# A change to a kernel

A Trainium2 kernel in Tile. Each change is traced through the code before it is run; then its result is given, and at the end why.

## The inputs

From the reference program:

~~~python
kernel_name = 'mk_macaron_d2_jaxref_r8_47e290'
~~~

The reference program's inputs, by name, type and shape:

~~~text
L0_attn_x: float32 [2, 1024, 128]
L0_attn_W_qkv: float32 [384, 128]
L0_attn_b_qkv: float32 [384]
L0_ffn_Win: float32 [128, 64]
L0_ffn_bin_: float32 [64]
L0_ffn_W1: float32 [64, 16]
L0_ffn_b1: float32 [64, 16]
L0_ffn_W2: float32 [64, 16]
L0_ffn_b2: float32 [64]
L0_ffn_Wout: float32 [64, 128]
L0_ffn_bout: float32 [128]
L1_attn_Wi_f: float32 [772, 128]
L1_attn_conv_w_f: float32 [512, 1, 4]
L1_attn_conv_b_f: float32 [512]
L1_attn_dt_bias_f: float32 [4]
L1_attn_A_log_f: float32 [4]
L1_attn_D_f: float32 [4]
L1_attn_norm_w_f: float32 [256]
L1_attn_Wo_f: float32 [128, 256]
L1_attn_Wi_b: float32 [772, 128]
L1_attn_conv_w_b: float32 [512, 1, 4]
L1_attn_conv_b_b: float32 [512]
L1_attn_dt_bias_b: float32 [4]
L1_attn_A_log_b: float32 [4]
L1_attn_D_b: float32 [4]
L1_attn_norm_w_b: float32 [256]
L1_attn_Wo_b: float32 [128, 256]
L1_ffn_gate_w: float32 [8, 128]
L1_ffn_w1: float32 [8, 128, 448]
L1_ffn_w2: float32 [8, 448, 128]
L1_ffn_w3: float32 [8, 128, 448]
~~~

## The kernel

This version passes the check below. Parts that the changes do not touch are left out, as marked.

~~~python
import heapq
import math
from contextlib import ExitStack
from itertools import chain
import numpy as np
import concourse.bass as bass
import concourse.tile as tile
from concourse import mybir
F32 = mybir.dt.float32
F32R = mybir.dt.float32r
I32 = mybir.dt.int32
AF = mybir.ActivationFunctionType
ALU = mybir.AluOpType
AX = mybir.AxisListType
PSUM = bass.MemoryType.PSUM
DRAM = bass.MemoryType.DRAM
B, T, D = 2, 1024, 128
NB = T // 128
E, CAP = 8, 320
NSLOT = E * CAP
FBS = (128, 128, 128, 64)
YB = 107
EPS = 1e-5
SCALE = 1.0 / math.sqrt(8.0)
BOUND = 40.0
S1, S2, S3, S4, S5 = (0.0, 1.0), (0.0, 1.0), (0.0, 1.0), (0.0, 1.5), (0.0, 1.0)
LG = (0, 1, 1)
MP = (0, 0)
BB = dict(A="0", C="1", Q="0", T="2", R="2", Z="3", Y="4", M="567", X="567")
BC = dict(A="0", C="15", Q="6", T="0", R="2", Z="3", Y="47")
BD = dict(A="0", C="1", Q="0", T="2", R="2", Z="3", Y="4", M="567", X="567")
BE = dict(A="01", M="234567", X="234567")
def _bc(ap, shape):
    return ap.broadcast_to(shape)
def _drive(main, *others):
    streams = (main,) + others
    heap = [(t, i) for i, (t, _, _) in enumerate(streams)]
    heapq.heapify(heap)
    while heap:
        t, i = heapq.heappop(heap)
        _, c, g = streams[i]
        for d in g:
            heapq.heappush(heap, (t + c * d, i))
            break
        else:
            if i == 0:
                return
class Net:
    def __init__(self, ctx, tc, I, out, stages=6):
        self.tc, self.nc, self.I, self.out, self.stages = tc, tc.nc, I, out, stages
        ec = ctx.enter_context
        pool = lambda st, name, **k: st.enter_context(tc.tile_pool(name=name, bufs=1, reuse_waits="tile", **k))
        self.cst = ec(tc.tile_pool(name="cst", bufs=1))
        self.sm = ec(tc.tile_pool(name="sm", bufs=2))
        self.dr = ec(tc.tile_pool(name="dr", bufs=1, space=DRAM))
        self.wp = pool(ctx, "wp")
        k4 = pool(ctx, "k4")
        A = ExitStack()
        self.big = pool(A, "att")
        with ExitStack() as S:
            self.ps, self.k4 = pool(S, "psA", space=PSUM), pool(S, "k4A")
            self.phase(13, False, A="012", B="34567")
            self.setup()
            if stages > 1:
                self.attw()
            self.run(self.start(0))
            if stages == 1:
                self.run(self.start(1))
        self.k4 = k4
        if stages > 1:
            self.md = self.big2 = pool(A, "att2")
            with ExitStack() as S:
                self.ps = pool(S, "psB", space=PSUM)
                self.phase(7, True, A="0", B="0")
                self.prep(0, 0)
                self.guard(0)
                self.attn(0, self.start(1))
                self.prep(1, 0)
                self.guard(1)
                self.attn(1, self.early())
        A.close()
        P = ExitStack()
        self.ps = pool(P, "psC", space=PSUM)
        self.phase(7, False, A="0", B="1", M="4567", X="23")
        self.big, self.mw, self.md = pool(ctx, "rest"), pool(ctx, "mw"), pool(ctx, "mdB")
        if stages > 3:
            self.moew()
        self.lnact = True
        pre = self.moe_pre if stages > 3 else None
        if stages < 6:
            if stages > 2:
                self.run(self.ffn0(1, pre))
            self.tail()
            P.close()
            return
        banks = lambda **k: setattr(self, "banks", k)
        g1 = self.ffn0(1, pre)
        _drive((S1[0], S1[1], self.moe(0)), (0, 1, g1))
        self.run(g1)
        banks(**BB)
        self.lgpool = LG[0]
        self.mambaw()
        self.mulpool = MP[0]
        m0, m1 = self.mamba(0, pre), self.mamba(1, pre)
        _drive((S2[0], S2[1], self.moe(1)), (0, 1, m0))
        banks(**BC)
        self.lgpool = LG[1]
        _drive((0, 1, m0), (S3[0], S3[1], m1))
        banks(**BD)
        self.lgpool = LG[2]
        f0, f1 = (chain(self.moe(b), self.gather(b), self.store(b)) for b in range(B))
        _drive((0, 1, m1), (S4[0], S4[1], f0))
        banks(**BE)
        _drive((0, 1, f1), (S5[0], S5[1], f0))
        P.close()
    def tail(self):
        self.banks = BB
        if self.stages > 3:
            self.run(chain(self.moe(0), self.moe(1)))
        if self.stages > 4:
            self.mambaw()
        for b in range(B):
            if self.stages > 4:
                self.run(self.mamba(b))
            elif self.stages > 3:
                self.run(self.gather(b))
            self.run(self.store(b))
    def store(self, b):
        for i in range(NB):
            self.nc.sync.dma_start(self.out[b, i * 128 : (i + 1) * 128, :], self.x[b][:, i, :])
            yield 0.2
    def early(self):
        if self.stages > 2:
            yield from self.ffn0(0, self.moe_pre if self.stages > 3 else None)
    def phase(self, nt4, shadow, **banks):
        self.nt4, self.shadow, self.banks, self.turn = nt4, shadow, banks, {}
        self.lnact = self.mulpool = self.lgpool = False
    @staticmethod
    def run(gen):
        for _ in gen:
            pass
    def start(self, b):
        yield from self.ffn0(b)
        if self.stages > 1:
            yield from self.qkv(b)
    def pt(self, tag, shape, name):
        q = self.banks[tag]
        k = self.turn[q] = self.turn.get(q, -1) + 1
        return self.ps.tile(shape, F32, name=name, tag="p" + q[k % len(q)], bufs=1)
    def pA(self, shape, name):
        return self.pt("A", shape, name)
    def pB(self, shape, name):
        return self.pt("B", shape, name)
    def t4(self, shape, name, dt=F32):
        return self.k4.tile(shape, dt, name=name, tag="t4", bufs=self.nt4)
    def t1(self, shape, name, bufs, dt=F32, tag=None):
        return self.md.tile(shape, dt, name=name, tag=tag or name, bufs=bufs)
    def ts(self, shape, name, dt=F32):
        n = math.prod(shape[1:])
        tag = "ts1" if n == 1 else "ts16" if n <= 16 else "ts"
        return self.sm.tile(shape, dt, name=name, tag=tag, bufs={"ts1": 16, "ts16": 20, "ts": 18}[tag])
    def ctile(self, name, shape, dt=F32):
        return self.cst.tile(shape, dt, name=name, tag=name)
    def cload(self, name, q=None, pool=None):
        ap = self.I[name]
        t = (pool or self.cst).tile(list(ap.shape), F32, name="c_" + name, tag="c_" + name)
        (q or self.nc.sync).dma_start(t, ap)
        return t
    def setup(self):
        nc, I = self.nc, self.I
        self.x, self.rt, self.lnout, self.lnh, self.ms, self.xc, self.cnt, self.sc = [], {}, {}, {}, {}, {}, {}, {}
        for b in range(B):
            t = self.ctile(f"x{b}", [128, NB, D])
            for n in range(2):
                nc.sync.dma_start(
                    t[:, n * 4 : n * 4 + 4, :], I["x"][b, n * 512 : (n + 1) * 512].rearrange("(i p) d -> p i d", p=128)
                )
            self.x.append(t)
        c = self.cload("consts", nc.scalar)
        self.ident = c[:, 0:128]
# ... lines 181 to 191 left out
        fpk = self.wp.tile([128, 4, D], F32, name="fpk", tag="W2")
# ... lines 193 to 201 left out
        self.V = self.wp.tile([128, 8, D], F32, name="V", tag="W4")
# ... lines 203 to 222 left out
        self.Xd = [self.dr.tile([NSLOT, D], F32, name=f"Xd{b}", tag=f"Xd{b}") for b in range(B)]
        self.Yd = [self.dr.tile([NSLOT, D], F32, name=f"Yd{b}", tag=f"Yd{b}") for b in range(B)]
# ... lines 225 to 230 left out
        self.gate = self.cload("gate", nc.scalar)
    def mambaw(self):
        nc, I = self.nc, self.I
        self.wz = self.wp.tile([128, 512], F32, name="wz", tag="W2")
        nc.sync.dma_start(self.wz, I["wz"])
        nc.gpsimd.tensor_scalar(self.wz, self.wz, 0.5, 0.0, ALU.mult, ALU.add)
        self.wx = self.wp.tile([128, 2, 4, 128], F32, name="wx", tag="W4")
# ... lines 238 to 248 left out
        hb = self.mw.tile([128, 2, 8], F32, name="hb", tag="hb")
        nc.sync.dma_start(hb, I["headp"].partition_broadcast(128))
        self.dtb = hb[:, 0, :]
        self.Abc = self.mw.tile([128, 8], F32, name="Abc", tag="Abc")
# ... lines 253 to 255 left out
        self.Dg = self.mw.tile([128, 4, 128], F32, name="Dg", tag="Dg")
        for j in range(4):
            nc.gpsimd.tensor_scalar(self.Dg[:, j, :], self.ident, dc[:, j : j + 1], 0.0, ALU.mult, ALU.add)
        kr = self.mw.tile([128, 256], F32R, name="kr", tag="kr")
        kc = self.t4([128, 256], "kc")
        nc.sync.dma_start(kc, I["kmask"])
        nc.vector.tensor_copy(kr, kc)
        self.Kr = (kr[:, 0:128], kr[:, 128:256])
    def ln(self, b, h):
        nc = self.nc
        x = self.x[b]
        if self.lnh.get(b) is None:
            small = lambda name, w, n: self.sm.tile([128, NB] + w, F32, name=name, tag=name, bufs=n)
            self.lnh[b] = small("st", [6], 2), small("mv", [2], 3), small("ve", [], 3), small("rs", [], 3), small("nm", [], 3)
            self.lnout[b] = self.t4([128, NB, D], "xn"), self.t4([128, T], "xT")
            st, mv, ve, rs, nm = self.lnh[b]
        else:
            st, mv, ve, rs, nm = self.lnh[b]
            self.lnh[b] = None
        xn, xT = self.lnout[b]
        q = slice(h * 4, h * 4 + 4)
        for i in range(h * 4, h * 4 + 4):
            nc.vector.bn_stats(st[:, i, :], x[:, i, :])
            nc.vector.bn_aggr(mv[:, i, :], st[:, i, :])
        nc.vector.tensor_scalar(ve[:, q], mv[:, q, 1], EPS, None, ALU.add)
        nc.gpsimd.tensor_tensor(rs[:, q], ve[:, q], self.nhalf[:, q], ALU.pow)
        nc.vector.scalar_tensor_tensor(nm[:, q], mv[:, q, 0], -1.0, rs[:, q], ALU.mult, ALU.mult)
        for i in range(h * 4, h * 4 + 4):
            if not self.shadow and (i % 2 or self.lnact):
                nc.scalar.activation(xn[:, i, :], x[:, i, :], AF.Identity, bias=nm[:, i : i + 1], scale=rs[:, i : i + 1])
            else:
                nc.vector.tensor_scalar(xn[:, i, :], x[:, i, :], rs[:, i : i + 1], nm[:, i : i + 1], ALU.mult, ALU.add)
        pt = self.pA([128, 512], "pt")
        for i in range(4):
            nc.tensor.transpose(pt[:, i * 128 : (i + 1) * 128], xn[:, h * 4 + i, :], self.ident)
        (nc.scalar.copy if h == 0 and not self.shadow else nc.vector.tensor_copy)(xT[:, h * 512 : (h + 1) * 512], pt)
    def proj(self, w, xT, n, ps=None):
        if ps is None:
            ps = self.pB([128, 512], "proj")
        self.nc.tensor.matmul(ps, w, xT[:, n * 512 : (n + 1) * 512], start=True, stop=True)
        return ps
    def ffn0(self, b, then=None):
        nc = self.nc
        fb = self.fbias[1 if self.shadow else 0]
        for n in range(2):
            self.ln(b, n)
            xs = self.x[b][:, n * 4 : n * 4 + 4, :]
            nc.gpsimd.tensor_tensor(xs, xs, _bc(fb.unsqueeze(1), [128, 4, D]), ALU.add)
            yield 3.0
        xn, xT = self.lnout[b]
        x = self.x[b].rearrange("p i d -> p (i d)")
        for n in range(2):
            ps = self.proj(self.win2, xT, n)
            sg = self.t4([128, 2, 512], "sg")
            s2 = sg[:, 0]
            if self.shadow:
                nc.vector.tensor_scalar(s2, ps, self.bin2, None, ALU.add)
                g = sg[:, 1]
                rr = self.t4([128, 2, 512], "rr")
                for j in range(8):
                    rj = rr[:, j % 2]
                    nc.vector.tensor_scalar(rj, s2, self.w1c[:, j : j + 1], self.nb1[:, j : j + 1], ALU.mult, ALU.max)
                    if j == 0:
                        nc.vector.tensor_scalar(g, rj, self.w2c[:, 0:1], None, ALU.mult)
                    else:
                        nc.vector.scalar_tensor_tensor(g, rj, self.w2c[:, j : j + 1], g, ALU.mult, ALU.add)
                po = self.pB([128, 4, D], "po")
                for i in range(4):
                    nc.tensor.matmul(po[:, i, :], g[:, i * 128 : (i + 1) * 128], self.wo2h, start=True, stop=True)
            else:
                nc.scalar.activation(s2, ps, AF.Identity, bias=self.bin2)
                r = []
                for j in range(8):
                    if j % 2 == 0:
                        rr = self.t4([128, 2, 512], "r")
                    w = self.w1c[:, j : j + 1]
                    rj = rr[:, j % 2]
                    if j in self.jmax:
                        nc.vector.tensor_scalar(rj, s2, w, self.nb1[:, j : j + 1], ALU.mult, ALU.max)
                    else:
                        nc.scalar.activation(rj, s2, AF.Relu, bias=self.b1c[:, j : j + 1], scale=w)
                    r.append(rj)
                po = self.pB([128, 4, D], "po")
                for i in range(4):
                    for j in range(8):
                        nc.tensor.matmul(
                            po[:, i, :], r[j][:, i * 128 : (i + 1) * 128], self.V[:, j, :], start=(j == 0), stop=(j == 7)
                        )
            xs = x[:, n * 512 : (n + 1) * 512]
            nc.vector.tensor_add(xs, xs, po.rearrange("p i d -> p (i d)"))
            yield 8.0
            if then:
                yield from then(b, n)
    def attw(self):
        nc = self.nc
        self.wqkv = self.cload("wqkv", nc.scalar, self.big)
        self.bqk = self.cload("bqk", nc.scalar, self.big)
        self.bv = self.big.tile([128, D], F32, name="bv", tag="bv")
        nc.scalar.dma_start(self.bv, self.I["bv"].partition_broadcast(128))
        self.cs = self.cload("rope", nc.sync, self.big)
        qk = self.big.tile([128, 3, T], F32R, name="qk", tag="qk")
        self.qS, self.kst = [qk[:, 0, :], qk[:, 1, :]], qk[:, 2, :]
        nc.gpsimd.memset(qk[:, 0:2, :].bitcast(F32), 0.0)
        nc.gpsimd.memset(qk[:, 2, :].bitcast(F32), 1.0)
        self.vaug = [self.big.tile([128, NB, 168], F32, name=f"va{b}", tag=f"va{b}") for b in range(B)]
        for va in self.vaug:
            nc.gpsimd.memset(va, 0.0)
            nc.vector.memset(va[:, :, 0:144].rearrange("p k (h c) -> p k h c", c=9)[:, :, :, 8:9], 1.0)
        self.shift = [self.dr.tile([32, T], F32, name=f"shift{b}", tag=f"shift{b}") for b in range(B)]
        row = self.t4([32, T], "row")
        nc.vector.memset(row, 0.0)
        for b in range(B):
            nc.sync.dma_start(self.shift[b], row)
        self.split = [[] for _ in range(B)]
        self.flag()
    def flag(self):
        nc = self.nc
        sq = self.t4([128, 2, 128], "sq")
        wq = self.wqkv[:, 0:4, :].rearrange("p (a c) m -> p a c m", c=2)[:, :, 0, :]
        nc.vector.tensor_mul(sq, wq, wq)
# ... lines 376 to 386 left out
        fl = self.sm.tile([1, 1], I32, name="fl", tag="fl", bufs=1)
        nc.vector.tensor_scalar(fl, bm, (BOUND / (SCALE * (D + 1))) ** 2, None, ALU.is_gt)
        self.rv = nc.values_load(fl[0:1, 0:1], min_val=0, max_val=1)
    def qkv(self, b):
# ... lines 391 to 394 left out
        xn, xT = self.lnout[b]
        for t in range(2):
# ... lines 397 to 406 left out
            hi, lo = (self.big.tile([128, T], F32R, name="hl", tag="hl", bufs=8) for _ in range(2))
# ... lines 408 to 426 left out
    def guard(self, b):
        nc, tc = self.nc, self.tc
        with tc.If(self.rv > 0):
            if True:
                q, k = (self.t4([128, T], "rot") for _ in range(2))
                for r, (hi, lo) in zip((q, k), self.split[b]):
                    nc.vector.tensor_add(r, hi, lo)
                mxq = self.t1([128, 16, NB], "mxq", 1)
                qm = self.t4([128, T], "qm")
                for h in range(16):
                    nc.vector.tensor_scalar(qm, q, self.headm[:, h : h + 1], None, ALU.mult)
                    for i in range(NB):
                        mh = self.ts([128, 2], "mh")
                        for n in range(2):
                            ps = self.proj(qm[:, i * 128 : (i + 1) * 128], k, n)
                            nc.vector.tensor_reduce(mh[:, n : n + 1], ps, AX.X, ALU.max)
                        nc.vector.tensor_max(mxq[:, h, i : i + 1], mh[:, 0:1], mh[:, 1:2])
                pm = self.pA([128, 128], "pm")
                nc.tensor.transpose(pm, mxq.rearrange("p h i -> p (h i)"), self.ident)
                sh = self.t1([128, 128], "sh", 1)
                nc.vector.tensor_scalar(sh, pm, -1.0, None, ALU.mult)
                shh = self.t1([128, 128], "shh", 1, F32R)
                shl = self.t1([128, 128], "shl", 1, F32R)
                nc.vector.tensor_copy(shh, sh)
                nc.vector.tensor_sub(shl, sh, shh.bitcast(F32))
                for h in range(16):
                    for t, s in enumerate((shh, shl)):
                        nc.sync.dma_start(
                            self.shift[b][2 * h + t, :].rearrange("(i q) -> i q", q=128),
                            s.bitcast(F32)[h * NB : (h + 1) * NB, :],
                        )
    def prep(self, b, hg):
        nc = self.nc
        qhl, khl = self.split[b]
        qS, kst = self.qS[hg % 2], self.kst
        src = slice(hg * 32, hg * 32 + 32)
        for t, (iq, ik) in enumerate(((0, 0), (0, 1), (1, 0))):
            dst = slice(t * 32, t * 32 + 32)
            nc.sync.dma_start(kst.bitcast(F32)[dst, :], khl[ik][src, :])
            nc.sync.dma_start(qS.bitcast(F32)[dst, :], qhl[iq][src, :])
        kS = self.big2.tile([128, 4, T], F32R, name="kS", tag="kS", bufs=2)
        for h in range(4):
            nc.gpsimd.tensor_scalar(kS[:, h, :], kst.bitcast(F32), self.hsel[:, h : h + 1], 1.0, ALU.mult, ALU.mult)
        self.ready = qS, kS
    def shifts(self, b, hg):
        self.nc.sync.dma_start(self.ready[0].bitcast(F32)[96:104, :], self.shift[b][hg * 8 : hg * 8 + 8, :])
        return self.ready
    def attn(self, b, side):
        nc, tc = self.nc, self.tc
        va = self.vaug[b]
        S = {0: self.shifts(b, 0)}
        U = [(hg, n, kb) for hg in range(4) for n in range(2) for kb in range(NB)]
        P, av = {}, {}
        def scores(u):
            hg, n, kb = U[u]
            qS, kS = S[hg]
            P[u] = self.big2.tile([128, 4, 512], F32, name="P", tag="P", bufs=2)
            for pr in range(2):
                sc = self.ps.tile([128, 2, 512], F32, name="sc", tag="p2", bufs=3)
# ... lines 486 to 494 left out
        def values(u):
            hg, n, kb = U[u]
            if kb == 0:
                av[hg, n] = self.ps.tile([128, 512], F32, name="av", tag="av", bufs=1)
# ... lines 499 to 513 left out
        def finish(u):
            hg, n, kb = U[u]
            avs = av.pop((hg, n))
            pT = self.ps.tile([128, 2, 512], F32, name="pT", tag="p2", bufs=3)
# ... lines 518 to 520 left out
            rin = self.sm.tile([128, 4, 4, 1], F32, name="rin", tag="rin", bufs=2)
# ... lines 522 to 527 left out
        with tc.manual_schedule(engines={mybir.EngineType.PE, mybir.EngineType.Activation}):
            for u in range(len(U) + 2):
                if u < len(U):
# ... lines 531 to 534 left out
                    scores(u)
                if 0 <= u - 1 < len(U):
                    values(u - 1)
                if u >= 2 and U[u - 2][2] == NB - 1:
                    finish(u - 2)
        with tc.high_priority(offset=tc.cur_priority - p0):
            self.run(side)
    def moew(self):
        nc = self.nc
        self.w13h, self.w13l = [], []
        self.w2 = self.big.tile([128, E, 4, D], F32, name="w2", tag="w2")
        nc.sync.dma_start(self.w2[:, :, 0:3, :], self.I["w2a"])
        for q in range(2):
            nc.sync.dma_start(self.w2[64 * q : 64 * q + 64, q::2, 3, :], self.I["w2b"][:, q::2])
        for e in range(E):
            t = self.big.tile([128, 2, 896], F32R, name="w13", tag=f"w13{e}")
            h, l = t[:, 0], t[:, 1]
            for k, (c0, c1) in enumerate(((0, 256), (256, 512), (512, 704), (704, 896))):
                raw = self.t1([128, c1 - c0], "raw", 6, tag="u")
                nc.sync.dma_start(raw, self.I["w13"][:, e, c0:c1])
                hk, lk = h[:, c0:c1], l[:, c0:c1]
                nc.scalar.activation(hk, raw, AF.Copy, scale=0.5 if k % 2 == 0 else 1.0)
                if k % 2 == 0:
                    nc.vector.scalar_tensor_tensor(lk, raw, 0.5, hk.bitcast(F32), ALU.mult, ALU.subtract)
                else:
                    nc.vector.tensor_sub(lk, raw, hk.bitcast(F32))
            self.w13h.append(h), self.w13l.append(l)
    def route(self, b, h):
        nc = self.nc
        xT = self.lnout[b][1]
        sh3 = [128, 4, E]
        pl = self.pA(sh3, "pl")
        for i in range(4):
            c = h * 4 + i
            nc.tensor.matmul(pl[:, i, :], xT[:, c * 128 : (c + 1) * 128], self.gate, start=True, stop=True)
        st = lambda name, shape=sh3, dt=F32: self.ts(shape, name, dt)
        mx = st("lmx", [128, 4, 1])
        nc.vector.tensor_reduce(mx, pl, AX.X, ALU.max)
        lg = st("lg")
        nc.vector.tensor_tensor(lg, pl, _bc(mx, sh3), ALU.subtract)
        ex = st("ex")
        nc.scalar.activation(ex, lg, AF.Exp)
        sme = st("sme", [128, 4, 1])
        nc.vector.tensor_reduce(sme, ex, AX.X, ALU.add)
        nc.vector.reciprocal(sme, sme)
        p = st("p")
        nc.vector.tensor_tensor(p, ex, _bc(sme, sh3), ALU.mult)
        desc = self.desc.rearrange("p (i e) -> p i e", e=E)
        ohs, ms = [], []
        cur = p
        for k in range(2):
            m = st(f"m{k}", [128, 4, 1])
            nc.vector.tensor_reduce(m, cur, AX.X, ALU.max)
            eq = st(f"eq{k}")
            nc.vector.tensor_tensor(eq, cur, _bc(m, sh3), ALU.is_equal)
            nc.vector.tensor_mul(eq, eq, desc)
            mm = st(f"mm{k}", [128, 4, 1])
            nc.vector.tensor_reduce(mm, eq, AX.X, ALU.max)
            oh = st(f"oh{k}")
            nc.vector.tensor_tensor(oh, eq, _bc(mm, sh3), ALU.is_equal)
            ohs.append(oh), ms.append(m)
            if k == 0:
                cur = st("p2")
                nc.vector.scalar_tensor_tensor(cur, oh, -2.0, p, ALU.mult, ALU.add)
        small = lambda name, w, dt=F32, n=2: self.sm.tile([128] + w, dt, name=name, tag=name, bufs=n)
        if h == 0:
            self.rt[b] = small("ix", [2, NB], I32), small("ixg", [2, NB], I32), small("wk", [2, NB])
            self.cnt[b] = small("cnt", [E, 4])
        ix, ixg, wk = self.rt[b]
        M = st("M", [128, E, 4])
        nc.vector.tensor_add(M.rearrange("p e i -> p i e"), ohs[0], ohs[1])
        Mf = M.rearrange("p e i -> p (e i)")
        inc = self.cnt[b] if h == 0 else st("inc", [128, E, 4])
        nc.vector.tensor_tensor_scan(inc.rearrange("p e i -> p (e i)"), self.scanm, Mf, 0.0, ALU.mult, ALU.add)
        pp = self.pA([128, E * 4], "pp")
        nc.tensor.matmul(pp, self.Um1, Mf, start=True, stop=False)
        if h == 1:
            tot = st("tot", [128, E, 4])
            nc.vector.tensor_tensor(tot, inc, _bc(self.cnt[b][:, :, 3:4], [128, E, 4]), ALU.add)
            inc = tot
        nc.tensor.matmul(pp, self.ones, inc.rearrange("p e i -> p (e i)"), start=False, stop=True)
        big = st("big", [128, E * 4])
        nc.vector.tensor_scalar(big, pp, CAP + 0.5, 1e6, ALU.is_gt, ALU.mult)
        v = st("v", [128, E * 4])
        nc.vector.tensor_add(v, pp, self.soff)
        nc.vector.tensor_add(v, v, big)
        vv = v.rearrange("p (e i) -> p i e", i=4)
        q = slice(h * 4, h * 4 + 4)
        d = st("d", [128, 2, 4])
        for k in range(2):
            t = st(f"t{k}")
            nc.vector.tensor_mul(t, ohs[k], vv)
            nc.vector.tensor_reduce(d[:, k], t, AX.X, ALU.add)
        nc.vector.tensor_copy(ix[:, :, q], d)
        dg = st("dg", [128, 2, 4])
        nc.vector.tensor_scalar(dg, d, float(NSLOT - 1), None, ALU.min)
        nc.vector.tensor_copy(ixg[:, :, q], dg)
        nc.vector.tensor_scalar(d, d, float(NSLOT), 0.5, ALU.is_lt, ALU.mult)
        for k in range(2):
            nc.vector.tensor_mul(wk[:, k, q], d[:, k], ms[k].rearrange("p i o -> p (i o)"))
    def moe_pre(self, b, h):
        nc, tc = self.nc, self.tc
        self.ln(b, h)
        yield 3.0
        self.route(b, h)
        yield 4.0
        xn = self.lnout[b][0]
        ix = self.rt[b][0]
        if h == 0:
            self.sc[b] = []
        for i in range(h * 4, h * 4 + 4):
            for k in range(2):
                ins = nc.gpsimd.indirect_dma_start(
                    out=self.Xd[b],
                    out_offset=bass.IndirectOffsetOnAxis(ap=ix[:, k, i : i + 1], axis=0),
                    in_=xn[:, i, :],
                    in_offset=None,
                    bounds_check=NSLOT - 1,
                    oob_is_err=False,
                )
                for q in self.sc[b]:
                    tc.declare_no_dep(ins.ins, q.ins, reason="the rows of a scatter are disjoint")
                self.sc[b].append(ins)
            yield 2.2
    def moe(self, b):
# ... lines 660 to 662 left out
        def mm(ps, e, c0, n=128):
            w = slice(c0, c0 + n)
            wh, wl, (xh, xl) = self.w13h[e], self.w13l[e], xs[e]
            nc.tensor.matmul(ps, wh[:, w], xh, start=True, stop=False)
            nc.tensor.matmul(ps, wh[:, w], xl, start=False, stop=False)
            nc.tensor.matmul(ps, wl[:, w], xh, start=False, stop=True)
        def gated(p1, p3, tag, bufs, pool):
            th = self.t1([128, CAP], "th", 2)
            nc.scalar.activation(th, p1, AF.Tanh)
            u = self.t1([128, CAP], tag, bufs)
            nc.vector.scalar_tensor_tensor(u, th, 1.0, p3, ALU.add, ALU.mult)
            if pool:
                h1 = self.t1([128, CAP], "h1", 1)
                nc.scalar.copy(h1, p1)
                nc.gpsimd.tensor_mul(u, u, h1)
            else:
                nc.vector.tensor_mul(u, u, p1)
            return u
        def block(e, f):
            p1, p3 = self.pt("M", [128, CAP], "ph1"), self.pt("M", [128, CAP], "ph3")
            mm(p1, e, (0, 128, 512)[f])
            mm(p3, e, (256, 384, 704)[f])
            gs.setdefault(e, []).append(gated(p1, p3, "u", 6, f == 1 and self.mulpool))
        def tail(e):
            p1, p3 = self.pt("M", [128, CAP], "ph1"), self.pt("M", [128, CAP], "ph3")
            for p, c0 in ((p1, 640), (p3, 832)):
                mm(p, e + 1, c0 - 64)
                mm(p[0:64, :], e, c0, 64)
            gs[e, "t"] = gated(p1, p3, "ut", 2, False)
# ... lines 692 to 716 left out
        yield 4.0
    def gather(self, b, blocks=range(NB)):
        nc = self.nc
        Yd = self.Yd[b]
        ix, ixg, wk = self.rt[b]
        for i in blocks:
            for k in range(2):
                yg = self.t1([128, D], "yg", 3)
                nc.gpsimd.indirect_dma_start(
                    out=yg,
                    out_offset=None,
                    in_=Yd,
                    in_offset=bass.IndirectOffsetOnAxis(ap=ixg[:, k, i : i + 1], axis=0),
                    bounds_check=NSLOT - 1,
                    oob_is_err=False,
                )
                xi = self.x[b][:, i, :]
                nc.vector.scalar_tensor_tensor(xi, yg, wk[:, k, i : i + 1], xi, ALU.mult, ALU.add)
            yield 2.2
# ... lines 736 to 751 left out
    def yout(self, b, e, gs):
        nc = self.nc
        Yd = self.Yd[b]
        py = self.pt("X", [YB, 3, D], "py")
        for j in range(3):
            s0 = min(j * YB, CAP - YB)
            sl = slice(s0, s0 + YB)
            for f in range(3):
                nc.tensor.matmul(py[:, j, :], gs[e][f][:, sl], self.w2[:, e, f, :], start=(f == 0), stop=False)
            r0 = 64 * (e % 2)
            nc.tensor.matmul(
                py[:, j, :],
                gs[e - e % 2, "t"][r0 : r0 + 64, sl],
                self.w2[r0 : r0 + 64, e, 3, :],
                start=False,
                stop=True,
                tile_position=(r0, 0),
            )
        y = self.t1([YB, 3, D], "y", 2)
        nc.scalar.copy(y, py)
        r0 = e * CAP
        nc.sync.dma_start(Yd[r0 : r0 + 2 * YB, :].rearrange("(j p) d -> p j d", p=YB), y[:, 0:2, :])
        nc.sync.dma_start(Yd[r0 + 2 * YB : r0 + CAP, :], y[3 * YB - CAP :, 2, :])
    def conv(self, d, qt, xT):
        nc = self.nc
        W = T // 4
        cc = self.t4([128, 4, W], "cc")
        t0 = qt * W
        edge = qt == (0 if d == 0 else 3)
        w0, wn = (t0, W) if edge else (t0 - 3 if d == 0 else t0, W + 3)
        o0 = t0 - w0
        for j in range(4):
            ps = self.pt("C", [128, wn], "pcv")
            nc.tensor.matmul(ps, self.wx[:, d, j, :], xT[:, w0 : w0 + wn], start=True, stop=True)
            c = cc[:, j, :]
            cw = self.convw[:, d, j]
            nc.scalar.activation(c, ps[:, o0 : o0 + W], AF.Identity, bias=self.convb[:, d, j], scale=cw[:, 3:4])
            for k in range(3):
                s = 3 - k
                if not edge:
                    o, i_ = c, ps[:, 3 - s : 3 - s + W] if d == 0 else ps[:, s : s + W]
                elif d == 0:
                    o, i_ = c[:, s:], ps[:, : W - s]
                else:
                    o, i_ = c[:, : W - s], ps[:, s:W]
                nc.vector.scalar_tensor_tensor(o, i_, cw[:, k : k + 1], o, ALU.mult, ALU.add)
            if j % 2:
                th = self.t1([128, 2, W], "cth", 1)
                c = cc[:, j - 1 : j + 1, :]
                nc.scalar.activation(th, c, AF.Tanh)
                nc.vector.scalar_tensor_tensor(c, th, 1.0, c, ALU.add, ALU.mult)
        return cc
    def steps(self, b, n):
        nc, sm = self.nc, self.sm
        xT = self.lnout[b][1]
        sh = [128, NB, 8]
        mt = lambda name, shape, dt=F32: sm.tile(shape, dt, name=name, tag=name, bufs=2)
        if self.ms.get(b) is None:
            self.ms[b] = mt("dt", sh), mt("dAs", [128, NB, 2, 8]), mt("ee", [128, 3, 2, NB, 4])
        dt, dAs, ee = self.ms[b]
        if True:
            hh = [128, 4, 8]
            dA, dAr = self.ts(hh, "dA"), self.ts(hh, "dAr", F32R)
            k = slice(n * 4, n * 4 + 4)
            pd = self.pA(hh, "pd")
            for i in range(4):
                c = n * 4 + i
                nc.tensor.matmul(pd[:, i, :], xT[:, c * 128 : (c + 1) * 128], self.wdt, start=True, stop=True)
            v = self.ts(hh, "dv")
            nc.vector.tensor_tensor(v, pd, _bc(self.dtb.unsqueeze(1), hh), ALU.add)
            a = self.ts(hh, "da")
            nc.vector.scalar_tensor_tensor(a, v, -1.0, v, ALU.mult, ALU.max)
            e = self.ts(hh, "de")
            nc.scalar.activation(e, a, AF.Exp, scale=-1.0)
            z = self.ts(hh, "dz")
            nc.vector.tensor_scalar(z, e, 2.0, None, ALU.add)
            nc.vector.reciprocal(z, z)
            nc.vector.tensor_mul(z, z, e)
            w = self.ts(hh, "dw")
            nc.vector.tensor_mul(w, z, z)
            q = self.ts(hh, "dq")
            nc.vector.tensor_scalar(q, w, 2.0 / 15.0, None, ALU.mult)
            for m in (13, 11, 9, 7, 5, 3):
                nc.vector.scalar_tensor_tensor(q, q, 2.0 / m, w, ALU.add, ALU.mult)
            nc.vector.scalar_tensor_tensor(q, q, 2.0, z, ALU.add, ALU.mult)
            nc.vector.scalar_tensor_tensor(dt[:, k], v, 0.0, q, ALU.max, ALU.add)
            nc.vector.tensor_tensor(dA, dt[:, k], _bc(self.Abc.unsqueeze(1), hh), ALU.mult)
            nc.vector.tensor_copy(dAr, dA)
            nc.gpsimd.tensor_copy(dAs[:, k, 0, :], dAr.bitcast(F32))
            nc.vector.tensor_sub(dAs[:, k, 1, :], dA, dAr.bitcast(F32))
            pc = self.pA([128, 3, 2, 4, 4], "pc")
            for d in range(2):
                r = dA[:, :, 4 * d : 4 * d + 4]
                nc.tensor.matmul(pc[:, 0, d], self.Ule if d == 0 else self.Lge, r, start=True, stop=True)
                nc.tensor.matmul(pc[:, 1, d], self.Kr[d].bitcast(F32), r, start=True, stop=True)
                nc.tensor.matmul(pc[:, 2, d], self.ones, r, start=True, stop=True)
            for j in range(3):
                nc.scalar.activation(ee[:, j, :, k, :], pc[:, j], AF.Exp)
            for d in range(2):
                nc.vector.tensor_mul(ee[:, 1, d, k], ee[:, 1, d, k], dt[:, k, 4 * d : 4 * d + 4])
    def mamba_head(self, b, h):
        yield from self.gather(b, range(h * 4 + 3, h * 4 - 1, -1))
        self.ln(b, h)
        yield 3.0
        self.steps(b, h)
        yield 3.0
    def mamba(self, b, then=None):
        nc = self.nc
        self.ms[b] = None
        yield from self.mamba_head(b, 1)
        xT = self.lnout[b][1]
        dt, dAs, ee = self.ms[b]
        xc = [{}, {}]
        s4 = [128, 4, 64]
        H = [None, None]
        A, Bs = {}, {}
        def ch(i, d):
            return i if d == 0 else NB - 1 - i
        def part_a(i, d):
            ci = ch(i, d)
            x0, x1, Bc, Cc = (xc[d][ci // 2][:, j, (ci % 2) * 128 : (ci % 2 + 1) * 128] for j in range(4))
            pt = self.pt("Q", [128, 512], "ptm")
            for j, s in enumerate((x0, x1, Bc)):
                nc.tensor.transpose(pt[:, j * 128 : (j + 1) * 128], s, self.ident)
            nc.tensor.matmul(pt[:, 384:512], Bc, Cc, start=True, stop=True)
            xb = self.t1([128, 384], "xb", 3)
            nc.scalar.copy(xb, pt[:, 0:384])
            msk = self.Ule if d == 0 else self.Lge
            Gm = self.t1([128, 1, 128], "Gm", 2)
            nc.vector.tensor_mul(Gm[:, 0, :], pt[:, 384:512], msk)
            rds, four = [], [128, 4, 128]
            for q in range(2):
                rd = self.t1(four, "rd", 3, F32R)
                a = dAs[:, ci, q, 4 * d : 4 * d + 4]
                nc.gpsimd.tensor_tensor(rd, _bc(msk.unsqueeze(1), four), _bc(a.unsqueeze(2), four), ALU.mult)
                rds.append(rd)
            pD = self.pt("R", [128, 512], "pD")
            for q in range(2):
                nc.tensor.matmul(pD, self.Kr[d], rds[q].rearrange("p h t -> p (h t)"), start=(q == 0), stop=(q == 1))
            L = self.t1([128, 4, 128], "L", 3)
# ... lines 892 to 901 left out
        def part_b(i, d):
            ci = ch(i, d)
            L, xb, xdt, xde, x0, x1, Cc = A.pop((i, d))
            fl = lambda t: t.rearrange("p h c -> p (h c)")
            bch = lambda ap: _bc(ap.unsqueeze(2), s4)
            pz = self.pt("Z", [128, 2, 256], "pzh")
            nc.tensor.matmul(pz[:, 0], xT[:, ci * 128 : (ci + 1) * 128], self.wz[:, d * 256 : (d + 1) * 256], start=True, stop=True)
            zs = self.t1([128, 256], "zs", 2)
            nc.scalar.activation(zs, pz[:, 0], AF.Tanh)
            nc.vector.scalar_tensor_tensor(zs, zs, 1.0, pz[:, 0], ALU.add, ALU.mult)
            py = self.pt("Y", [128, 2, 4, 64], "pym")
            for j, xj in enumerate((x0, x1)):
                nc.tensor.matmul(py[:, 0, 2 * j : 2 * j + 2, :], xj, self.Dg[:, 2 * d + j, :], start=(j == 0), stop=False)
            for h in range(4):
                nc.tensor.matmul(py[:, 0, h, :], L[:, h, :], xdt[:, h, :], start=False, stop=(h == 3))
            y = self.t1(s4, "ym", 3)
            if i > 0:
                nc.tensor.matmul(fl(py[:, 1]), Cc, fl(H[d]), start=True, stop=True)
                nc.vector.tensor_tensor(y, py[:, 1], bch(ee[:, 0, d, ci]), ALU.mult)
                nc.vector.tensor_add(y, y, py[:, 0])
            else:
                nc.scalar.copy(y, py[:, 0])
            if i < NB - 1:
                nc.tensor.matmul(pz[:, 1], xb[:, 256:384], fl(xde), start=True, stop=True)
                Hn = self.t1(s4, f"H{b}", 2)
                if i == 0:
                    nc.vector.tensor_copy(fl(Hn), pz[:, 1])
                else:
                    nc.gpsimd.tensor_tensor(Hn, H[d], bch(ee[:, 2, d, ci]), ALU.mult)
                    nc.vector.tensor_add(fl(Hn), fl(Hn), pz[:, 1])
                H[d] = Hn
            yf = fl(y)
            nc.vector.tensor_mul(yf, yf, zs)
            ss = self.ts([128, 1], "ss")
            nc.scalar.activation(fl(py[:, 0]), yf, AF.Square, accum_out=ss)
            rs = self.ts([128, 1], "rsm")
            nc.vector.tensor_scalar(ss, ss, 4.0 / 256.0, 4.0 * EPS, ALU.mult, ALU.add)
            nc.gpsimd.tensor_tensor(rs, ss, self.nhalf[:, 0:1], ALU.pow)
            Bs[i, d] = yf, rs
        def part_c(i, d):
            ci = ch(i, d)
            yf, rs = Bs.pop((i, d))
            pT = self.pt("T", [128, 3, 128], "pTm")
            for j in range(2):
                nc.tensor.transpose(pT[:, j, :], yf[:, j * 128 : (j + 1) * 128], self.ident)
            yT = self.t1([128, 2, 128], "yT", 2)
            nc.scalar.copy(yT, pT[:, 0:2, :])
            for j in range(2):
                nc.tensor.matmul(pT[:, 2, :], yT[:, j, :], self.wo[:, d, j, :], start=(j == 0), stop=(j == 1))
            xi = self.x[b][:, ci, :]
            nc.vector.scalar_tensor_tensor(xi, pT[:, 2, :], rs, xi, ALU.mult, ALU.add)
        S = [(i, d) for d in (1, 0) for i in range(NB)]
        def cv(k):
            i, d = S[k]
            q = ch(i, d) // 2
            xc[d][q] = self.conv(d, q, xT)
        cv(0)
        yield 5.0
        for k in range(len(S) + 2):
            if 0 <= k - 2:
                part_c(*S[k - 2])
                yield 1.0
                i, d = S[k - 2]
                if d == 0 and i % 4 == 3 and then:
                    yield from then(b, i // 4)
            if 0 <= k - 1 < len(S):
                part_b(*S[k - 1])
                yield 2.0
            if k < len(S):
                part_a(*S[k])
                yield 2.0
            if k == 1:
                yield from self.mamba_head(b, 0)
            if k % 2 == 1 and k + 1 < len(S):
                cv(k + 1)
                yield 5.0
# ... lines 978 to 995 left out
def _rope():
    f = np.float32
    freqs = (f(1.0) / np.power(f(10000.0), np.arange(0, 8, 2, dtype=f) / f(8))).astype(f)
    ang = (np.arange(T, dtype=f)[:, None] * freqs[None, :]).astype(f)
    cos, sin = np.cos(ang).astype(f), np.sin(ang).astype(f)
    ch = np.arange(128)
    i = (ch % 8) // 2
    c = cos[:, i].T
    s = sin[:, i].T * np.where(ch % 2 == 0, f(-1), f(1))[:, None]
    return np.stack([c, s], 1).astype(f)
def _arrays(inp):
    g = {k: np.asarray(v) for k, v in inp.items()}
    A = {}
# ... lines 1009 to 1028 left out
    W, bb = g["L0_attn_W_qkv"], g["L0_attn_b_qkv"]
# ... lines 1030 to 1056 left out
def build(nc, arrays, stages=6):
    I = {
        k: nc.dram_tensor(f"in_{k}_dram", v.shape, mybir.dt.from_np(v.dtype), kind="ExternalInput").ap()
        for k, v in arrays.items()
    }
    out = nc.dram_tensor("out_0_dram", (B, T, D), F32, kind="ExternalOutput").ap()
    with tile.TileContext(nc, schedule_with_timeline_sim=True) as tc, ExitStack() as ctx:
        Net(ctx, tc, I, out, stages)
def kernel(**inputs):
    import concourse.bacc as bacc
    from concourse.bass_utils import run_bass_kernel_spmd
    A = _arrays(inputs)
    nc = bacc.Bacc("TRN2", target_bir_lowering=False, num_devices=1)
    build(nc, A)
    r = run_bass_kernel_spmd(nc, [{f"in_{k}_dram": v for k, v in A.items()}], core_ids=[0])
    return r.results[0]["out_0_dram"]
~~~

## The check

Each version is built for the chip and then run in the instruction-level simulator with its race detector on. The run must end, and the outputs must be finite and agree with the reference within bounds. A version can fail by a data race, a semaphore race, a deadlock, NaN or inf, wrong values, a read of memory that it has not written, or a refusal by the build. The simulator fills memory that was never written with NaN and refuses most reads of bytes that still belong to an earlier tile. Tile gives a tile its slot at its first write; tiles of one tag take their slots in the order in which the code first writes them, while other ready work may be reordered; a deadlock over slots is found when the kernel is built.

## Change 1, to the kernel above

~~~diff
--- before.py
+++ after.py
@@ -26,6 +26,8 @@
 S1, S2, S3, S4, S5 = (0.0, 1.0), (0.0, 1.0), (0.0, 1.0), (0.0, 1.5), (0.0, 1.0)
 LG = (0, 1, 1)
 MP = (0, 0)
+Y = (3.0, 3.0, 3.0)
+SLOTS = dict(t="6", r="01", sg="23", xnt="4", xTt="5", xn1="6", xnp="6", xT0="4", xT1="5", xn0="6", cc0="01", cc1="23")
 BB = dict(A="0", C="1", Q="0", T="2", R="2", Z="3", Y="4", M="567", X="567")
 BC = dict(A="0", C="15", Q="6", T="0", R="2", Z="3", Y="47")
 BD = dict(A="0", C="1", Q="0", T="2", R="2", Z="3", Y="4", M="567", X="567")
@@ -59,7 +61,7 @@
         self.big = pool(A, "att")
         with ExitStack() as S:
             self.ps, self.k4 = pool(S, "psA", space=PSUM), pool(S, "k4A")
-            self.phase(13, False, A="012", B="34567")
+            self.phase(dict(t="0123456789abc"), False, A="012", B="34567")
             self.setup()
             if stages > 1:
                 self.attw()
@@ -71,7 +73,7 @@
             self.md = self.big2 = pool(A, "att2")
             with ExitStack() as S:
                 self.ps = pool(S, "psB", space=PSUM)
-                self.phase(7, True, A="0", B="0")
+                self.phase(dict(t="0123456"), True, A="0", B="0")
                 self.prep(0, 0)
                 self.guard(0)
                 self.attn(0, self.start(1))
@@ -81,7 +83,7 @@
         A.close()
         P = ExitStack()
         self.ps = pool(P, "psC", space=PSUM)
-        self.phase(7, False, A="0", B="1", M="4567", X="23")
+        self.phase(SLOTS, False, A="0", B="1", M="4567", X="23")
         self.big, self.mw, self.md = pool(ctx, "rest"), pool(ctx, "mw"), pool(ctx, "mdB")
         if stages > 3:
             self.moew()
@@ -132,8 +134,8 @@
     def early(self):
         if self.stages > 2:
             yield from self.ffn0(0, self.moe_pre if self.stages > 3 else None)
-    def phase(self, nt4, shadow, **banks):
-        self.nt4, self.shadow, self.banks, self.turn = nt4, shadow, banks, {}
+    def phase(self, slots, shadow, **banks):
+        self.slots, self.shadow, self.banks, self.turn = slots, shadow, banks, {}
         self.lnact = self.mulpool = self.lgpool = False
     @staticmethod
     def run(gen):
@@ -151,14 +153,16 @@
         return self.pt("A", shape, name)
     def pB(self, shape, name):
         return self.pt("B", shape, name)
-    def t4(self, shape, name, dt=F32):
-        return self.k4.tile(shape, dt, name=name, tag="t4", bufs=self.nt4)
+    def t4(self, shape, name, role="t"):
+        q = self.slots.get(role, self.slots["t"])
+        k = self.turn["s" + q] = self.turn.get("s" + q, -1) + 1
+        return self.k4.tile(shape, F32, name=name, tag="s" + q[k % len(q)], bufs=1)
     def t1(self, shape, name, bufs, dt=F32, tag=None):
         return self.md.tile(shape, dt, name=name, tag=tag or name, bufs=bufs)
-    def ts(self, shape, name, dt=F32):
+    def ts(self, shape, name, b=0, dt=F32):
         n = math.prod(shape[1:])
-        tag = "ts1" if n == 1 else "ts16" if n <= 16 else "ts"
-        return self.sm.tile(shape, dt, name=name, tag=tag, bufs={"ts1": 16, "ts16": 20, "ts": 18}[tag])
+        tag, bufs = ("ts1", 8) if n == 1 else ("ts16", 10) if n <= 16 else ("ts", 14)
+        return self.sm.tile(shape, dt, name=name, tag=f"{tag}{b}", bufs=bufs)
     def ctile(self, name, shape, dt=F32):
         return self.cst.tile(shape, dt, name=name, tag=name)
     def cload(self, name, q=None, pool=None):
@@ -261,13 +265,14 @@
         nc.sync.dma_start(kc, I["kmask"])
         nc.vector.tensor_copy(kr, kc)
         self.Kr = (kr[:, 0:128], kr[:, 128:256])
-    def ln(self, b, h):
+    def ln(self, b, h, kind="t", half=False):
         nc = self.nc
         x = self.x[b]
         if self.lnh.get(b) is None:
             small = lambda name, w, n: self.sm.tile([128, NB] + w, F32, name=name, tag=name, bufs=n)
             self.lnh[b] = small("st", [6], 2), small("mv", [2], 3), small("ve", [], 3), small("rs", [], 3), small("nm", [], 3)
-            self.lnout[b] = self.t4([128, NB, D], "xn"), self.t4([128, T], "xT")
+            xT = None if half else self.t4([128, T], "xT", "xT" + kind)
+            self.lnout[b] = self.t4([128, NB, D], "xn", "xn" + kind), xT
             st, mv, ve, rs, nm = self.lnh[b]
         else:
             st, mv, ve, rs, nm = self.lnh[b]
@@ -288,7 +293,11 @@
         pt = self.pA([128, 512], "pt")
         for i in range(4):
             nc.tensor.transpose(pt[:, i * 128 : (i + 1) * 128], xn[:, h * 4 + i, :], self.ident)
-        (nc.scalar.copy if h == 0 and not self.shadow else nc.vector.tensor_copy)(xT[:, h * 512 : (h + 1) * 512], pt)
+        if half:
+            xT = self.lnout[b, h] = self.sm.tile([128, 512], F32, name="xTh", tag="xTh", bufs=1)
+        else:
+            xT = xT[:, h * 512 : (h + 1) * 512]
+        (nc.scalar.copy if h == 0 and not self.shadow else nc.vector.tensor_copy)(xT, pt)
     def proj(self, w, xT, n, ps=None):
         if ps is None:
             ps = self.pB([128, 512], "proj")
@@ -306,7 +315,7 @@
         x = self.x[b].rearrange("p i d -> p (i d)")
         for n in range(2):
             ps = self.proj(self.win2, xT, n)
-            sg = self.t4([128, 2, 512], "sg")
+            sg = self.t4([128, 2, 512], "sg", "sg")
             s2 = sg[:, 0]
             if self.shadow:
                 nc.vector.tensor_scalar(s2, ps, self.bin2, None, ALU.add)
@@ -324,22 +333,23 @@
                     nc.tensor.matmul(po[:, i, :], g[:, i * 128 : (i + 1) * 128], self.wo2h, start=True, stop=True)
             else:
                 nc.scalar.activation(s2, ps, AF.Identity, bias=self.bin2)
-                r = []
+                po = self.pB([128, 4, D], "po")
                 for j in range(8):
                     if j % 2 == 0:
-                        rr = self.t4([128, 2, 512], "r")
+                        rr = self.t4([128, 2, 512], "r", "r")
                     w = self.w1c[:, j : j + 1]
                     rj = rr[:, j % 2]
                     if j in self.jmax:
                         nc.vector.tensor_scalar(rj, s2, w, self.nb1[:, j : j + 1], ALU.mult, ALU.max)
                     else:
                         nc.scalar.activation(rj, s2, AF.Relu, bias=self.b1c[:, j : j + 1], scale=w)
-                    r.append(rj)
-                po = self.pB([128, 4, D], "po")
-                for i in range(4):
-                    for j in range(8):
+                    for i in range(4):
                         nc.tensor.matmul(
-                            po[:, i, :], r[j][:, i * 128 : (i + 1) * 128], self.V[:, j, :], start=(j == 0), stop=(j == 7)
+                            po[:, i, :],
+                            rj[:, i * 128 : (i + 1) * 128],
+                            self.V[:, j, :],
+                            start=(j == 0 and i == 0),
+                            stop=(j == 7 and i == 3),
                         )
             xs = x[:, n * 512 : (n + 1) * 512]
             nc.vector.tensor_add(xs, xs, po.rearrange("p i d -> p (i d)"))
@@ -561,13 +571,12 @@
             self.w13h.append(h), self.w13l.append(l)
     def route(self, b, h):
         nc = self.nc
-        xT = self.lnout[b][1]
+        xT = self.lnout[b, h]
         sh3 = [128, 4, E]
         pl = self.pA(sh3, "pl")
         for i in range(4):
-            c = h * 4 + i
-            nc.tensor.matmul(pl[:, i, :], xT[:, c * 128 : (c + 1) * 128], self.gate, start=True, stop=True)
-        st = lambda name, shape=sh3, dt=F32: self.ts(shape, name, dt)
+            nc.tensor.matmul(pl[:, i, :], xT[:, i * 128 : (i + 1) * 128], self.gate, start=True, stop=True)
+        st = lambda name, shape=sh3, dt=F32: self.ts(shape, name, b, dt)
         mx = st("lmx", [128, 4, 1])
         nc.vector.tensor_reduce(mx, pl, AX.X, ALU.max)
         lg = st("lg")
@@ -634,7 +643,7 @@
             nc.vector.tensor_mul(wk[:, k, q], d[:, k], ms[k].rearrange("p i o -> p (i o)"))
     def moe_pre(self, b, h):
         nc, tc = self.nc, self.tc
-        self.ln(b, h)
+        self.ln(b, h, "p", True)
         yield 3.0
         self.route(b, h)
         yield 4.0
@@ -772,10 +781,10 @@
         r0 = e * CAP
         nc.sync.dma_start(Yd[r0 : r0 + 2 * YB, :].rearrange("(j p) d -> p j d", p=YB), y[:, 0:2, :])
         nc.sync.dma_start(Yd[r0 + 2 * YB : r0 + CAP, :], y[3 * YB - CAP :, 2, :])
-    def conv(self, d, qt, xT):
+    def conv(self, b, d, qt, xT):
         nc = self.nc
         W = T // 4
-        cc = self.t4([128, 4, W], "cc")
+        cc = self.t4([128, 4, W], "cc", f"cc{b}")
         t0 = qt * W
         edge = qt == (0 if d == 0 else 3)
         w0, wn = (t0, W) if edge else (t0 - 3 if d == 0 else t0, W + 3)
@@ -811,25 +820,25 @@
         dt, dAs, ee = self.ms[b]
         if True:
             hh = [128, 4, 8]
-            dA, dAr = self.ts(hh, "dA"), self.ts(hh, "dAr", F32R)
+            dA, dAr = self.ts(hh, "dA", b), self.ts(hh, "dAr", b, F32R)
             k = slice(n * 4, n * 4 + 4)
             pd = self.pA(hh, "pd")
             for i in range(4):
                 c = n * 4 + i
                 nc.tensor.matmul(pd[:, i, :], xT[:, c * 128 : (c + 1) * 128], self.wdt, start=True, stop=True)
-            v = self.ts(hh, "dv")
+            v = self.ts(hh, "dv", b)
             nc.vector.tensor_tensor(v, pd, _bc(self.dtb.unsqueeze(1), hh), ALU.add)
-            a = self.ts(hh, "da")
+            a = self.ts(hh, "da", b)
             nc.vector.scalar_tensor_tensor(a, v, -1.0, v, ALU.mult, ALU.max)
-            e = self.ts(hh, "de")
+            e = self.ts(hh, "de", b)
             nc.scalar.activation(e, a, AF.Exp, scale=-1.0)
-            z = self.ts(hh, "dz")
+            z = self.ts(hh, "dz", b)
             nc.vector.tensor_scalar(z, e, 2.0, None, ALU.add)
             nc.vector.reciprocal(z, z)
             nc.vector.tensor_mul(z, z, e)
-            w = self.ts(hh, "dw")
+            w = self.ts(hh, "dw", b)
             nc.vector.tensor_mul(w, z, z)
-            q = self.ts(hh, "dq")
+            q = self.ts(hh, "dq", b)
             nc.vector.tensor_scalar(q, w, 2.0 / 15.0, None, ALU.mult)
             for m in (13, 11, 9, 7, 5, 3):
                 nc.vector.scalar_tensor_tensor(q, q, 2.0 / m, w, ALU.add, ALU.mult)
@@ -851,10 +860,11 @@
                 nc.vector.tensor_mul(ee[:, 1, d, k], ee[:, 1, d, k], dt[:, k, 4 * d : 4 * d + 4])
     def mamba_head(self, b, h):
         yield from self.gather(b, range(h * 4 + 3, h * 4 - 1, -1))
-        self.ln(b, h)
-        yield 3.0
+        yield Y[0]
+        self.ln(b, h, str(b))
+        yield Y[1]
         self.steps(b, h)
-        yield 3.0
+        yield Y[2]
     def mamba(self, b, then=None):
         nc = self.nc
         self.ms[b] = None
@@ -932,9 +942,9 @@
                 H[d] = Hn
             yf = fl(y)
             nc.vector.tensor_mul(yf, yf, zs)
-            ss = self.ts([128, 1], "ss")
+            ss = self.ts([128, 1], "ss", b)
             nc.scalar.activation(fl(py[:, 0]), yf, AF.Square, accum_out=ss)
-            rs = self.ts([128, 1], "rsm")
+            rs = self.ts([128, 1], "rsm", b)
             nc.vector.tensor_scalar(ss, ss, 4.0 / 256.0, 4.0 * EPS, ALU.mult, ALU.add)
             nc.gpsimd.tensor_tensor(rs, ss, self.nhalf[:, 0:1], ALU.pow)
             Bs[i, d] = yf, rs
@@ -954,7 +964,7 @@
         def cv(k):
             i, d = S[k]
             q = ch(i, d) // 2
-            xc[d][q] = self.conv(d, q, xT)
+            xc[d][q] = self.conv(b, d, q, xT)
         cv(0)
         yield 5.0
         for k in range(len(S) + 2):
~~~

### Trace

1. The diff, in order.
 - Constants: `Y` and the map `SLOTS` are added.
 - The three `phase` calls: the slot count becomes a map (13 names, 7 names, `SLOTS`).
 - `phase`: stores `self.slots`.
 - `t4`: takes a role, rotates over the role's string, tag "s" + character, bufs=1, always F32.
 - `ts`: tags per batch, depths 8, 10, 14 instead of 16, 20, 18 shared.
 - `ln`: gains `kind` and `half`. With `half` no `xT` is made, and `xTh` [128, 512] (pool `sm`, bufs=1) goes to `lnout[b, h]`.
 - `ffn0`: roles "sg" and "r"; `po` is allocated earlier; the loops over j and i are swapped; new start/stop flags.
 - `route`: reads `lnout[b, h]` at local index i, with `b` passed to `ts`.
 - `moe_pre`: calls `ln(b, h, "p", True)`.
 - `conv`, `steps`, `part_b`, `cv`: pass `b`.
 - `mamba_head`: one more yield, and kind str(b).

2. Does the new accumulation in `ffn0` keep its sums? `po` [128, 4, 128] F32 is 2048 bytes, one bank. At j=0, i=0 `start` is true: the bits of the whole bank are cleared and columns 0..127 are overwritten. At j=0, i=1..3 there is no start, the bits of those columns are clear, so each overwrites. At j=1..7 all bits are set, so each adds. The Trainium skill's PSUM page states exactly this: the first start clears the 2 KiB bank over the written quadrants, and later groups on disjoint columns overwrite. All four j=0 matmuls need the same `rj`, and matmuls complete in program order. `stop` falls on j=7, i=3, and `tensor_add` follows. The sums are right.

3. Can `po` block on its bank? In phase C, B="1", so `proj` and `po` share p1. The only reader of `ps` is `activation(s2, ps, ...)`, traced before the first `po` matmul. The bank frees.

4. Are two "r" slots enough? Tiles rr0..rr3 take 0, 1, 0, 1. rr2 waits for rr0, whose readers are the matmuls of j=0 and 1, now traced before rr2 is written. The old order (all matmuls last) would have needed four, and the swapped loops remove that need. "sg" alternates 2 and 3.

5. Fixed rotation in the shadow phase: `ffn0(0, moe_pre)` takes xn, xT, sg, rr, xn(p), sg, rr: indices 0..6. xT (1) is last read for n=1 and xn(p) (4) by `moe_pre(0, 1)`. Nothing revisits either slot inside seven. The t4 tiles of `qkv`, `setup` and `flag` are partly left out, so their distance is not counted.

6. Does anything read `None` as `xT`? `moe_pre` sets `lnout[b] = (xn, None)`. `ffn0` took `xn, xT = self.lnout[b]` before its loop, and `mamba` took `xT` after its first head. `mamba_head(b, 0)` at k=1 runs before `then` at k=13, so `steps` still sees the mamba `xT`. On the second half call the `half` branch builds `xTh` without using `xT`. `route` reads `lnout[b, h]`, written by the `ln` just before; i*128 covers 0..511. Every name has a writer.

7. `xTh` with one buffer: its readers are the four `pl` matmuls of `route`. Another batch's `xTh` waits only for those, and they need bank A and the gate. If m1's `ln` falls between the two (a 3.0 yield), its `pt` takes bank 0 and releases it on its own copy. No loop over `xTh` arises where that `ln` is `mamba_head`'s, which writes no `xTh`.

8. Depths in `ts`. `route` for h=1 writes in class "ts": lg, ex, p, eq0, oh0, p2, eq1, oh1, M, inc, tot, big, v, t0, t1, fifteen in all. t1 (14) takes lg's place (0), dead after `ex`. oh0 (4) is last read for t0 (13), before index 18. "ts16" has mx, sme, m0, mm0, m1, mm1, d, dg: eight of ten. `ts1` gets ss and rsm per `part_b`; rsm is read one step later, and eight places cover four steps. `steps` has eight hh tiles of fourteen. All fit.

9. Space: "ts" grows by about ten 128-byte tiles at the printed shapes and `xTh` adds 2048 bytes; the smaller classes keep their counts doubled over batches. k4 keeps seven 4 KiB slots. The total cannot be formed from printed lines.

10. Slot 6 in phase C serves xn0, xn1, xnp and role "t". Can a holder of slot 6 stay live across another's first write? `ffn0(1)` holds xnp from its half 0 to half 1; `moe(0)` runs beside it, and whether its left-out loader calls `t4` is not shown. `mambaw` writes `kc` after `self.run(g1)`, so xnp's accessors are all traced by then.

11. Two mambas in S3. m1's xn1 is taken at 4*2.2 + 3 = 11.8. Its second half comes at k=1: 8.8+9+5 = 22.8, +2 = 24.8, +4 = 28.8, +11.8 = 40.6. For m0: the k=1 trip ends at 51.6; each pair of trips adds 15, so k=11 ends at 126.6, k=12 at 131.6, and `part_c` of k=13 gives xnp0 at 132.6. Its second half comes at k=17: 148.4+9 = 157.4, 162.4, 167.4, 170.4, 171.4.

12. m0 enters S3 already advanced by the length of `moe(1)`, named τ. The intervals, `xnp0`'s taken up to its second `route` at 174.4, cross when 132.6-τ < 40.6 and 174.4-τ > 11.8, thus 92 < τ < 162.6. In that case `xn1` waits for `xnp0` (or the reverse), while `m1`'s `pt` on bank 0 must precede `m0`'s next `pTm` or `pl` on bank 0 (BC has A="0", T="0"): a deadlock at build. The yields of `moe` are left out except the last 4.0, so τ is not known. Eight experts at under about 11 units each stay safe.

13. Other pairs: cc0 in "01" holds cc(12) and cc(14), while cc(10) ended at k=12; cc1 in "23" likewise. xT0 in 4 and xT1 in 5 live alone once `ffn0(1)` is over. xnp1 against xnp0, counted in the same way, would need τ below 41.8. In S4 only m1 is shown using slot 6.

14. Weighing: no printed line gives wrong values, an unwritten read or an illegal operand. The riskiest access is xn1 against xnp0 on slot 6, closed only if m1's second head is traced before m0 reaches k=13, which the printed code leaves to τ. The map otherwise counts lifetimes exactly, seven live tiles in seven slots. The forecast is a pass, with a slot deadlock as the main alternative.

Verdict before the run: it passes the check (chance of passing: 66 in 100).

### Result

The version passed the check.

## Why change 1 passed

A near version deadlocked:

~~~text
DeadlockException: Deadlock detected!
Tile wz_6308 (needed by I-6309, InstDMACopy from kernel.py::239) is waiting for a slot of tag 'W2' of pool 'wp' (bufs=1); all of that tag's slots are held by fpk_88.
Tile wx_6311 (needed by I-6312, InstDMACopy from kernel.py::242) is waiting for a slot of tag 'W4' of pool 'wp' (bufs=1); all of that tag's slots are held by V_96.
Tile r_5440 (needed by I-5441, InstTensorScalarPtr from kernel.py::343) is waiting for a slot of tag 's0' of pool 'k4' (bufs=1); all of that tag's slots are held by xT_5347.
[cut]
~~~

From that version to this one:

~~~diff
--- before.py
+++ after.py
@@ -28,5 +28,5 @@
 MP = (0, 0)
 Y = (3.0, 3.0, 3.0)
-SLOTS = dict(t="01234", xn1="5", xnp="6", xT0="4", xT1="5", xn0="6", cc0="01", cc1="23")
+SLOTS = dict(t="6", r="01", sg="23", xnt="4", xTt="5", xn1="6", xnp="6", xT0="4", xT1="5", xn0="6", cc0="01", cc1="23")
 BB = dict(A="0", C="1", Q="0", T="2", R="2", Z="3", Y="4", M="567", X="567")
 BC = dict(A="0", C="15", Q="6", T="0", R="2", Z="3", Y="47")
@@ -316,5 +316,5 @@
         for n in range(2):
             ps = self.proj(self.win2, xT, n)
-            sg = self.t4([128, 2, 512], "sg")
+            sg = self.t4([128, 2, 512], "sg", "sg")
             s2 = sg[:, 0]
             if self.shadow:
@@ -334,8 +334,8 @@
             else:
                 nc.scalar.activation(s2, ps, AF.Identity, bias=self.bin2)
-                r = []
+                po = self.pB([128, 4, D], "po")
                 for j in range(8):
                     if j % 2 == 0:
-                        rr = self.t4([128, 2, 512], "r")
+                        rr = self.t4([128, 2, 512], "r", "r")
                     w = self.w1c[:, j : j + 1]
                     rj = rr[:, j % 2]
@@ -344,10 +344,11 @@
                     else:
                         nc.scalar.activation(rj, s2, AF.Relu, bias=self.b1c[:, j : j + 1], scale=w)
-                    r.append(rj)
-                po = self.pB([128, 4, D], "po")
-                for i in range(4):
-                    for j in range(8):
+                    for i in range(4):
                         nc.tensor.matmul(
-                            po[:, i, :], r[j][:, i * 128 : (i + 1) * 128], self.V[:, j, :], start=(j == 0), stop=(j == 7)
+                            po[:, i, :],
+                            rj[:, i * 128 : (i + 1) * 128],
+                            self.V[:, j, :],
+                            start=(j == 0 and i == 0),
+                            stop=(j == 7 and i == 3),
                         )
             xs = x[:, n * 512 : (n + 1) * 512]
~~~

The tightest place is `ffn0(1)` in phase C. Its `xT` must live until `proj(self.win2, xT, n)` at n=1, while the first half takes one `sg` and four `r` tiles.

In the near version every one of these roles fell back to `t="01234"`. Call order gives xT 0, xn 1, sg 2, r 3, r 4, then r 0. The third `r` needs slot 0, and the message says so: `r_5440` waits for tag `s0`, held by `xT_5347`. The n=1 projection that would free `xT` writes a `ps` on the same bank 1 as the n=0 `po`, after it in code order, and the `po` matmuls need all the `r` tiles. The waits of `wz` on `fpk` and of `wx` on `V` are likely consequences: `V` is read by those matmuls.

Here `xTt="5"` and `xnt="4"` keep both tiles out of the rotation, with `r="01"` and `sg="23"`. Two `r` slots suffice only because the matmuls of each `rj` are now issued inside the j loop. In the old order the third `r` would wait for a tile whose readers came later (not run).

The new flags keep the sums: one start clears the bank's bits, and the other column groups overwrite first, as the Trainium skill's PSUM page states. The slot rule comes from the code and the message.

On a chip. No chip run of this version is shown, and a pass in the simulator leaves that open.

The trace in hindsight. The forecast was right. Step 4 decided it, finding why two `r` slots suffice, and step 2 cleared the flags. No step asked what keeps `xT` apart from `r`, the fault the near version shows; step 14 only counts "seven live tiles in seven slots".

Step 5 is false: "takes xn, xT, sg" and "xT (1)". `ln` calls `t4` for xT first, so xT is 0 and xn 1; its conclusion stands.

Step 14 is false: "closed only if m1's second head is traced before m0 reaches k=13". By step 12's own bounds, τ above 162.6 is safe too.

The numbers of step 11 recount correctly. Step 12's "under about 11 units" is (92 - 4) / 8, which assumes that the left-out `moe` yields lie in eight equal experts. As a statement of safety it also lacks a lower bound: step 13 puts `xnp1` against `xnp0` for τ below 41.8, and it leaves out `xn1` against `xn0`, which cross for τ below 28.8. The pass settles that no slot deadlock arises in this schedule, without giving τ.

To carry over. When a tile rotation is split into fixed slots by role, list the tags in call order and check that no tile still to be read shares a tag with one first written before that read. Where a role gets fewer slots than the tiles a loop fills, check that each tile's readers are issued before its slot comes round again.
